# A change to a kernel

A Trainium2 kernel in raw Bass. Each change is traced through the code before it is run; then its result is given, and at the end why.

## The inputs

From the reference program:

~~~python
kernel_name = 'mk_seq_preln_d1_jaxref_r8_bb622b'
_drawn_inputs = setup_inputs
def setup_inputs(seed: int=0):
    np.random.seed(seed)
    _w = jnp.asarray
    def _L0_attn_setup():
        import jax, jax.numpy as jnp
        import numpy as np
        B, S, D, H = (4, 256, 128, 16)
        HD = D // H
        LN_EPS = 1e-05
        KERN_EPS = 1e-06
        def kernel_func(q, k):
            scores = jnp.einsum('bhqd,bhkd->bhqk', q, k) / jnp.sqrt(jnp.asarray(HD, q.dtype))
            w = jax.nn.relu(scores)
            return w / (jnp.sum(w, axis=-1, keepdims=True) + KERN_EPS)
        key = jax.random.key(seed)
        k1, k2, k3 = jax.random.split(key, 3)
        scale = 1.0 / np.sqrt(D)
        return {'x': jax.random.normal(k1, (B, S, D), dtype=jnp.float32), 'w_qkv': jax.random.normal(k2, (D, 3 * D), dtype=jnp.float32) * scale, 'w_out': jax.random.normal(k3, (D, D), dtype=jnp.float32) * scale, 'b_out': jnp.zeros((D,), dtype=jnp.float32), 'gamma': jnp.ones((D,), dtype=jnp.float32), 'beta': jnp.zeros((D,), dtype=jnp.float32)}
    _L0_attn_in = _L0_attn_setup()
    def _L0_ffn_setup():
        import jax, jax.numpy as jnp
        import numpy as np
        INPUT_SIZE = 128
        OUTPUT_SIZE = 128
        key = jax.random.key(seed)
        kx, kt, kp, ktn, kpn = jax.random.split(key, 5)
        x = jax.random.normal(kx, (8, 256, INPUT_SIZE), dtype=jnp.float32)
        theta = jax.random.normal(kt, (INPUT_SIZE, OUTPUT_SIZE), dtype=jnp.float32) * 0.02
        phi = jax.random.normal(kp, (INPUT_SIZE, OUTPUT_SIZE), dtype=jnp.float32) * 0.02
        theta_noise = jax.random.normal(ktn, (INPUT_SIZE, OUTPUT_SIZE), dtype=jnp.float32) * 0.01
        phi_noise = jax.random.normal(kpn, (INPUT_SIZE, OUTPUT_SIZE), dtype=jnp.float32) * 0.01
        return {'x': x, 'theta': theta, 'phi': phi, 'theta_noise': theta_noise, 'phi_noise': phi_noise}
    _L0_ffn_in = _L0_ffn_setup()
    _d = {'L0_attn_x': _L0_attn_in['x'], 'L0_attn_w_qkv': _L0_attn_in['w_qkv'], 'L0_attn_w_out': _L0_attn_in['w_out'], 'L0_attn_b_out': _L0_attn_in['b_out'], 'L0_attn_gamma': _L0_attn_in['gamma'], 'L0_attn_beta': _L0_attn_in['beta'], 'L0_ffn_theta': _L0_ffn_in['theta'], 'L0_ffn_phi': _L0_ffn_in['phi'], 'L0_ffn_theta_noise': _L0_ffn_in['theta_noise'], 'L0_ffn_phi_noise': _L0_ffn_in['phi_noise']}
    _x0 = _d['L0_attn_x']
    _d['L0_attn_x'] = jax.random.normal(jax.random.fold_in(jax.random.key(seed), 1), (1, 2048, 128), dtype=_x0.dtype)
    del _x0
    return _d
def setup_inputs(seed=0):
    import zlib
    import numpy as np
    out = dict(_drawn_inputs(seed))
    spreads = {'L0_attn_b_out': (0.0, 0.1), 'L0_attn_gamma': (1.0, 0.2), 'L0_attn_beta': (0.0, 0.1)}
    factors = {'L0_ffn_theta': 8.0, 'L0_ffn_theta_noise': 8.0}
    for name, (base, spread) in spreads.items():
        noise = np.random.default_rng([zlib.crc32(name.encode()), seed]).standard_normal(out[name].shape)
        drawn = base * np.exp(spread * noise) if base else spread * noise
        out[name] = jnp.asarray(drawn.astype(out[name].dtype))
    for name, factor in factors.items():
        out[name] = (out[name] * factor).astype(out[name].dtype)
    return out
~~~

## The kernel

This version passes the check below. Parts that the changes do not touch are left out, as marked.

~~~python
import math
from contextlib import ExitStack
import concourse.bass as bass
from concourse import mybir
F32 = mybir.dt.float32
F32R = mybir.dt.float32r
ALU = mybir.AluOpType
ACT = mybir.ActivationFunctionType
P = 128
S, D, H = 2048, 128, 16
HD = D // H
NT = S // P
TPC = 4
NC = NT // TPC
CW = TPC * P
G = 4
HPG = H // G
VW = 32
STEPS = G * NT
W_STEPS = 4
WARM_UP = 12
PSUM_PAIRS = 3
LN_EPS = 1e-5
DEN_EPS = 1e-6 * math.sqrt(HD)
TWO_PI = 2 * math.pi
ROUND = 1.5 * 2.0**23
TWO_PI_PARTS = (6.28125, 0.0019340515136718750, TWO_PI - 6.28125 - 0.0019340515136718750)
PI_BELOW = 3.1415925
NORM_SEQ = 2
POST_SEQ = 6
class Own:
    def __init__(self, engine, sem, base=0):
        self.engine, self.sem, self.base, self.n = engine, sem, base, 0
    def __call__(self, instruction):
        self.n += 1
        instruction.then_inc(self.sem, 1)
        self.engine.wait_ge(self.sem, self.base + self.n)
def block_kernel(nc, x, w_qkv, w_out, b_out, gamma, beta, theta, phi, theta_noise, phi_noise, out):
    x_v = x.rearrange("o (p t) d -> p (o t) d", p=P)
    out_v = out.rearrange("o (p t) d -> p (o t) d", p=P)
    ctx = ExitStack()
    with ctx:
        def sb(name, shape, dt=F32):
            return ctx.enter_context(nc.sbuf_tensor(name, shape, dt))
        def sem(name):
            return ctx.enter_context(nc.semaphore(name))
        ident = sb("ident", [P, P])
        x_sb = sb("x_sb", [P, NT, D])
        xn = sb("xn", [P, NT, D])
        x_beta = sb("x_beta", [P, NT, D])
# ... lines 51 to 53 left out
        wout_sb = sb("wout_sb", [P, D])
        bout_b = sb("bout_b", [P, D])
        gamma_b = sb("gamma_b", [P, D])
# ... lines 57 to 65 left out
        pv_sb = sb("pv_sb", [P, CW])
        den = sb("den", [P, TPC, HPG])
        o_sb = sb("o_sb", [P, TPC, D])
        oT = sb("oT", [P, CW])
        y = sb("y", [P, TPC, D])
        z = sb("z", [P, TPC, D])
        x1 = sb("x1", [P, TPC, D])
        x1n = sb("x1n", [P, TPC, D])
        x1T = sb("x1T", [P, CW])
        sq = sb("sq", [P, 2, CW])
        x2 = sb("x2", [P, TPC, D])
        angles = sb("angles", [P, 4, D])
        turns = sb("turns", [P, 2, D])
        ffn_w = sb("ffn_w", [P, 2, D])
        stats = sb("stats", [P, NT, 6])
# ... lines 81 to 83 left out
        stats_p = sb("stats_p", [P, TPC, 6])
        mv_p = sb("mv_p", [P, TPC, 2])
        iv_p = sb("iv_p", [P, TPC])
        spare = sb("spare", [P, 1])
        spare_act = sb("spare_act", [P, 1])
        rs_p = sb("rs_p", [P, TPC])
        sc = [ctx.enter_context(nc.psum_tensor(f"sc{i}", [P, 2, CW], F32)) for i in range(PSUM_PAIRS)]
        pv = [ctx.enter_context(nc.psum_tensor(f"pv{i}", [P, CW], F32)) for i in range(2)]
# ... lines 92 to 97 left out
        consts_loaded = sem("consts_loaded")
# ... lines 99 to 121 left out
        xb_ready = sem("xb_ready")
# ... lines 123 to 127 left out
        pv_done = sem("pv_done")
        pv_out = sem("pv_out")
        pvT_done = sem("pvT_done")
        norm_own = sem("norm_own")
        normed = sem("normed")
        oT_done = sem("oT_done")
        oT_ready = sem("oT_ready")
        proj_done = sem("proj_done")
        post_own = sem("post_own")
        y_ready = sem("y_ready")
        iv_ready = sem("iv_ready")
        rs_ready = sem("rs_ready")
        z_ready = sem("z_ready")
        z_own = sem("z_own")
        x1_ready = sem("x1_ready")
        x1n_ready = sem("x1n_ready")
        x1T_done = sem("x1T_done")
        x1T_ready = sem("x1T_ready")
        real_done = sem("real_done")
        imag_done = sem("imag_done")
        sq_ready = sem("sq_ready")
        sum_ready = sem("sum_ready")
        abs_ready = sem("abs_ready")
        x2_ready = sem("x2_ready")
        stored = sem("stored")
        def chunk(c):
            return bass.ds(c * TPC, TPC)
        def row(v, d):
            return v[:, :].unsqueeze(1).to_broadcast([P, d, D])
        with nc.Block() as block:
            @block.sync
            def _(sp):
# ... lines 160 to 173 left out
                def store(c):
                    sp.wait_ge(x2_ready, c + 1)
                    sp.dma_start(out_v[:, chunk(c), :], x2[:, :, :]).then_inc(stored, 16)
                def next_queries(c, g):
                    if isinstance(c, int):
                        sp.wait_ge(q_lo_ready, c + 2)
                    for s in scores:
                        sp.wait_ge(s, STEPS * c + NT * (g + 1))
                    replicate_q(c + 1, g)
# ... lines 183 to 206 left out
                with sp.Fori(1, NC - 1) as c:
                    next_queries(c, 0)
                    next_queries(c, 1)
                    store(c - 1)
                    next_queries(c, 2)
                    next_queries(c, 3)
                store(NC - 2)
                store(NC - 1)
                sp.wait_ge(stored, 16 * NC)
            @block.gpsimd
            def _(pool):
# ... lines 218 to 242 left out
                def post(c):
                    pool.wait_ge(z_ready, c + 1)
                    if not isinstance(c, int) or c > 0:
                        pool.wait_ge(x2_ready, c)
                    nc.gpsimd.tensor_tensor(y[:, :, :], z[:, :, :], row(gamma_b, TPC), ALU.mult).then_inc(z_own, 1)
                    pool.wait_ge(z_own, c + 1)
                    nc.gpsimd.tensor_tensor(x1[:, :, :], y[:, :, :], x_beta[:, chunk(c), :],
                                            ALU.add).then_inc(x1_ready, 1)
                    pool.wait_ge(sq_ready, 2 * c + 2)
                    nc.gpsimd.tensor_tensor(sq[:, 0, :], sq[:, 0, :], sq[:, 1, :], ALU.add).then_inc(sum_ready, 1)
                    pool.wait_ge(abs_ready, c + 1)
                    if not isinstance(c, int) or c > 0:
                        pool.wait_ge(stored, 16 * c)
                    nc.gpsimd.tensor_tensor(x2[:, :, :].rearrange("p t d -> p (t d)"), sq[:, 1, :],
                                            x1[:, :, :].rearrange("p t d -> p (t d)"),
                                            ALU.add).then_inc(x2_ready, 1)
                pool.wait_ge(xb_ready, 2 * NC)
                post(0)
                with pool.Fori(1, NC) as c:
                    post(c)
            @block.scalar
            def _(act):
                def root(c):
                    act.wait_ge(var_ready, c + 1)
                    nc.scalar.activation(rstd[:, chunk(c)], inv_var[:, chunk(c)], ACT.Sqrt).then_inc(rstd_ready, 1)
                def take_xT(c):
                    act.wait_ge(xT_done, c + 1)
                    nc.scalar.copy(xT[:, c * CW:(c + 1) * CW], xT_bank[c]).then_inc(xT_ready, 1)
# ... lines 271 to 273 left out
                def take_q(c):
                    act.wait_ge(q_done, c + 1)
                    nc.scalar.copy(q_hi[:, c * CW:(c + 1) * CW], q_bank[c]).then_inc(q_hi_ready, 1)
# ... lines 277 to 291 left out
                def relu_step(c, s):
                    act.wait_ge(scores[0], STEPS * c + s + 1)
                    nc.scalar.activation(w_buf[:, s % W_STEPS, 0:2, :], sc[2 * s % PSUM_PAIRS][:, :, :],
                                         ACT.Relu).then_inc(relu[0], 1)
                def take_pv(m):
                    act.wait_ge(pv_done, m + 1)
                    if not isinstance(m, int) or m > 0:
                        act.wait_ge(pvT_done, m)
                    nc.scalar.copy(pv_sb[:, :], pv[1 if take_pv.odd else 0][:, :]).then_inc(pv_out, 1)
                def trig():
                    act.wait_ge(angles_ready, 1)
                    nc.scalar.activation(ffn_w[:, :, :], angles[:, 0:2, :], ACT.Sin).then_inc(ffn_w_ready, 1)
                def sqrt_table():
                    nc.scalar.activation(spare_act[:, :], rstd[:, 0:1], ACT.Sqrt)
                def take_oT(j):
                    act.wait_ge(oT_done, j + 1)
                    nc.scalar.copy(oT[:, :], pv[1][:, :]).then_inc(oT_ready, 1)
                def post_root(j, n):
                    act.wait_ge(iv_ready, 2 * j + n + 1)
                    nc.scalar.activation(rs_p[:, :], iv_p[:, :], ACT.Sqrt).then_inc(rs_ready, 1)
                def take_x1T(j):
                    act.wait_ge(x1T_done, j + 1)
                    nc.scalar.copy(x1T[:, :], pv[0][:, :]).then_inc(x1T_ready, 1)
                def square(j, n):
                    act.wait_ge((real_done, imag_done)[n], j + 1)
                    if n == 0 and (not isinstance(j, int) or j > 0):
                        act.wait_ge(x2_ready, j)
                    nc.scalar.activation(sq[:, n, :], pv[0][:, :], ACT.Square).then_inc(sq_ready, 1)
                def magnitude(j):
                    act.wait_ge(sum_ready, j + 1)
                    nc.scalar.activation(sq[:, 1, :], sq[:, 0, :], ACT.Sqrt).then_inc(abs_ready, 1)
                def after_pass(j):
                    return [((0, 6), lambda: take_oT(j)), ((0, 11), lambda: post_root(j, 0)),
                            ((1, 3), lambda: post_root(j, 1)), ((1, 8), lambda: take_x1T(j)),
                            ((1, 10), lambda: square(j, 0)), ((1, 12), lambda: square(j, 1)),
                            ((1, 14), lambda: magnitude(j))]
                def run_pass(c, hooks):
                    for g in range(G):
                        for k in range(NT):
                            relu_step(c, NT * g + k)
                            if k == 1 and not (isinstance(c, int) and c == 0 and g == 0):
                                take_pv.odd = g % 2 == 0
                                take_pv(G * c + g - 1)
                            for at, hook in hooks:
                                if at == (g, k):
                                    hook()
# ... lines 338 to 343 left out
                take_pv.odd = True
                take_pv(G * NC - 1)
                for _, hook in after_pass(NC - 1):
                    hook()
            @block.vector
            def _(dve):
# ... lines 350 to 371 left out
                def take_k(c):
                    low_part(k_lo, k_hi, k_hi_ready, k_lo_ready, c, k_bank[c])
                def take_q(c):
                    low_part(q_lo, q_hi, q_hi_ready, q_lo_ready, c, q_bank[c])
# ... lines 376 to 386 left out
                def relu_step(c, s):
                    dve.wait_ge(scores[1], STEPS * c + s + 1)
                    nc.vector.tensor_scalar(w_buf[:, s % W_STEPS, 2:4, :], sc[(2 * s + 1) % PSUM_PAIRS][:, :, :],
                                            0.0, None, ALU.max).then_inc(relu[1], 1)
                def normalise(m, bank, g):
                    own = Own(dve, norm_own, NORM_SEQ * m)
                    pvT = bank[:, :].rearrange("p (t i v) -> p t i v", t=TPC, i=HPG)
                    dve.wait_ge(pvT_done, m + 1)
                    own(nc.vector.tensor_scalar_add(den[:, :, :], pvT[:, :, :, HD], DEN_EPS))
                    own(nc.vector.reciprocal(den[:, :, :], den[:, :, :]))
                    if g == 0 and not (isinstance(m, int) and m == 0):
                        dve.wait_ge(oT_done, m // G if isinstance(m, int) else normalise.chunk)
                    nc.vector.tensor_tensor(
                        o_sb[:, :, 32 * g:32 * g + 32].rearrange("p t (i d) -> p t i d", i=HPG),
                        pvT[:, :, :, 0:HD], den[:, :, :].unsqueeze(3).to_broadcast([P, TPC, HPG, HD]),
                        ALU.mult).then_inc(normed, 1)
# ... lines 403 to 413 left out
                    def subtract(part):
                        own(nc.vector.scalar_tensor_tensor(out=both, in0=turns[:, :, :], scalar=-part, in1=both,
                                                           op0=ALU.mult, op1=ALU.add))
# ... lines 417 to 422 left out
                class Post:
                    def __init__(self, j):
                        self.j = j
                        self.own = Own(dve, post_own, POST_SEQ * j)
                    def residual(self):
                        dve.wait_ge(proj_done, self.j + 1)
                        nc_y = nc.vector.tensor_tensor(y[:, :, :], pv[1][:, :].rearrange("p (t d) -> p t d", t=TPC),
                                                       xn[:, chunk(self.j), :], ALU.add)
                        nc_y.then_inc(y_ready, 1)
                        dve.wait_ge(y_ready, self.j + 1)
                    def stats(self, src):
                        for t in range(TPC):
                            last = nc.vector.bn_stats(stats_p[:, t, :], src[:, t, :])
                        self.own(last)
                    def second_stats(self):
                        dve.wait_ge(x1_ready, self.j + 1)
                        self.stats(x1)
                    def inverse(self):
                        nc.vector.memset(spare[:, :], 0.0)
                        for t in range(TPC):
                            last = nc.vector.bn_aggr(mv_p[:, t, :], stats_p[:, t, :])
                        self.own(last)
                        self.own(nc.vector.tensor_scalar_add(iv_p[:, :], mv_p[:, :, 1], LN_EPS))
                        nc.vector.reciprocal(iv_p[:, :], iv_p[:, :]).then_inc(iv_ready, 1)
                    def scale(self, dst, src, n, done, part):
                        if part == 0:
                            dve.wait_ge(rs_ready, 2 * self.j + n + 1)
                        for t in (2 * part, 2 * part + 1):
                            last = nc.vector.tensor_scalar(dst[:, t, :], src[:, t, :], mv_p[:, t, 0:1],
                                                           rs_p[:, t:t + 1], ALU.subtract, ALU.mult)
                        if part == 1:
                            last.then_inc(done, 1)
                def after_pass(j):
                    post = Post(j)
                    return [((0, 8), post.residual), ((0, 9), lambda: post.stats(y)), ((0, 10), post.inverse),
                            ((0, 12), lambda: post.scale(z, y, 0, z_ready, 0)),
                            ((0, 13), lambda: post.scale(z, y, 0, z_ready, 1)),
                            ((1, 1), post.second_stats), ((1, 2), post.inverse),
                            ((1, 5), lambda: post.scale(x1n, x1, 1, x1n_ready, 0)),
                            ((1, 6), lambda: post.scale(x1n, x1, 1, x1n_ready, 1))]
                def run_pass(c, hooks):
                    for g in range(G):
                        for k in range(NT):
                            relu_step(c, NT * g + k)
                            if k == 3 and not (isinstance(c, int) and c == 0 and g == 0):
                                normalise.chunk = c
                                normalise(G * c + g - 1, pv[(g + 1) % 2], (g - 1) % G)
                            for at, hook in hooks:
                                if at == (g, k):
                                    hook()
# ... lines 473 to 479 left out
                with dve.Fori(1, NC) as c:
                    run_pass(c, after_pass(c - 1))
                normalise(G * NC - 1, pv[1], G - 1)
                for _, hook in after_pass(NC - 1):
                    hook()
            @block.tensor
            def _(pe):
# ... lines 487 to 597 left out
                def transpose_tiles(bank, src, done):
                    for t in range(TPC):
                        last = nc.tensor.transpose(bank[:, t * P:(t + 1) * P], src(t), ident[:, :])
                    last.then_inc(done, 1)
                def transpose_pv(m, bank):
                    pe.wait_ge(pv_out, m + 1)
                    transpose_tiles(bank, lambda t: pv_sb[:, t * P:(t + 1) * P], pvT_done)
                def transpose_o(j):
                    pe.wait_ge(normed, G * j + G)
                    transpose_tiles(pv[1], lambda t: o_sb[:, t, :], oT_done)
                def project_out(j):
                    pe.wait_ge(oT_ready, j + 1)
                    for t in range(TPC):
                        last = nc.tensor.matmul(pv[1][:, t * P:(t + 1) * P], oT[:, t * P:(t + 1) * P], wout_sb[:, :],
                                                start=True, stop=True)
                    last.then_inc(proj_done, 1)
                def transpose_x1(j, last_chunk=False):
                    pe.wait_ge(x1n_ready, j + 1)
                    pe.wait_ge(normed, G * j + G + (0 if last_chunk else 1))
                    transpose_tiles(pv[0], lambda t: x1n[:, t, :], x1T_done)
                def ffn(j, n, done):
                    if n == 0:
                        pe.wait_ge(x1T_ready, j + 1)
                    else:
                        pe.wait_ge(sq_ready, 2 * j + 1)
                    for t in range(TPC):
                        last = nc.tensor.matmul(pv[0][:, t * P:(t + 1) * P], x1T[:, t * P:(t + 1) * P],
                                                ffn_w[:, n, :], start=True, stop=True)
                    last.then_inc(done, 1)
                def after_pass(j, last_chunk=False):
                    return [((0, 5), lambda: transpose_o(j)), ((0, 7), lambda: project_out(j)),
                            ((1, 7), lambda: transpose_x1(j, last_chunk)), ((1, 9), lambda: ffn(j, 0, real_done)),
                            ((1, 11), lambda: ffn(j, 1, imag_done))]
                def run_pass(c, hooks):
                    for s in range(STEPS):
                        score_step(c, s)
                        if s == 0:
                            if isinstance(c, int) and c == 0:
                                project_v(1)
                            else:
                                value_step(c - 1, STEPS - 1)
                            continue
                        g, k = divmod(s - 1, NT)
                        if k == 2 and not (isinstance(c, int) and c == 0 and g == 0):
                            transpose_pv(G * c + g - 1, pv[(g + 1) % 2])
                        for at, hook in hooks:
                            if at == (g, k):
                                hook()
                        value_step(c, s - 1)
# ... lines 647 to 655 left out
                transpose_pv(G * NC - 1, pv[1])
                for _, hook in after_pass(NC - 1, True):
                    hook()
_INS = ["x", "w_qkv", "w_out", "b_out", "gamma", "beta", "theta", "phi", "theta_noise", "phi_noise"]
def kernel(**inputs):
# ... lines 661 to 665 left out
    for name in _INS:
# ... lines 667 to 669 left out
        args.append(nc.dram_tensor(f"{name}_dram", a.shape, mybir.dt.from_np(a.dtype), kind="ExternalInput").ap())
    args.append(nc.dram_tensor("out_dram", (1, S, D), F32, kind="ExternalOutput").ap())
# ... lines 672 to 675 left out
~~~

## The check

Each version is built for the chip and then run in the instruction-level simulator with its race detector on. The run must end, and the outputs must be finite and agree with the reference within bounds. A version can fail by a data race, a semaphore race, a deadlock, NaN or inf, wrong values, a read of memory that it has not written, or a refusal by the build. The simulator fills memory that was never written with NaN and refuses most reads of bytes that still belong to an earlier tile.

## Change 1, to the kernel above

~~~diff
--- before.py
+++ after.py
@@ -27,14 +27,18 @@
 TWO_PI_PARTS = (6.28125, 0.0019340515136718750, TWO_PI - 6.28125 - 0.0019340515136718750)
 PI_BELOW = 3.1415925
 NORM_SEQ = 2
-POST_SEQ = 6
+POST_SEQ = 7
 class Own:
     def __init__(self, engine, sem, base=0):
         self.engine, self.sem, self.base, self.n = engine, sem, base, 0
-    def __call__(self, instruction):
+    def later(self, instruction):
         self.n += 1
         instruction.then_inc(self.sem, 1)
+    def wait(self):
         self.engine.wait_ge(self.sem, self.base + self.n)
+    def __call__(self, instruction):
+        self.later(instruction)
+        self.wait()
 def block_kernel(nc, x, w_qkv, w_out, b_out, gamma, beta, theta, phi, theta_noise, phi_noise, out):
     x_v = x.rearrange("o (p t) d -> p (o t) d", p=P)
     out_v = out.rearrange("o (p t) d -> p (o t) d", p=P)
@@ -68,11 +72,11 @@
         o_sb = sb("o_sb", [P, TPC, D])
         oT = sb("oT", [P, CW])
         y = sb("y", [P, TPC, D])
-        z = sb("z", [P, TPC, D])
         x1 = sb("x1", [P, TPC, D])
         x1n = sb("x1n", [P, TPC, D])
         x1T = sb("x1T", [P, CW])
-        sq = sb("sq", [P, 2, CW])
+        sq = sb("sq", [P, TPC, 2, D])
+        mag = sb("mag", [P, TPC, D])
         x2 = sb("x2", [P, TPC, D])
         angles = sb("angles", [P, 4, D])
         turns = sb("turns", [P, 2, D])
@@ -83,10 +87,10 @@
         rstd = sb("rstd", [P, NT])
         stats_p = sb("stats_p", [P, TPC, 6])
         mv_p = sb("mv_p", [P, TPC, 2])
-        iv_p = sb("iv_p", [P, TPC])
+        iv_p = sb("iv_p", [P, 2, TPC])
         spare = sb("spare", [P, 1])
         spare_act = sb("spare_act", [P, 1])
-        rs_p = sb("rs_p", [P, TPC])
+        rs_p = sb("rs_p", [P, 2, TPC])
         sc = [ctx.enter_context(nc.psum_tensor(f"sc{i}", [P, 2, CW], F32)) for i in range(PSUM_PAIRS)]
         pv = [ctx.enter_context(nc.psum_tensor(f"pv{i}", [P, CW], F32)) for i in range(2)]
         xT_bank = [sc[0][:, 0, :], sc[0][:, 1, :], pv[1][:, :], pv[1][:, :]]
@@ -133,25 +137,47 @@
         oT_done = sem("oT_done")
         oT_ready = sem("oT_ready")
         proj_done = sem("proj_done")
-        post_own = sem("post_own")
         y_ready = sem("y_ready")
-        iv_ready = sem("iv_ready")
-        rs_ready = sem("rs_ready")
-        z_ready = sem("z_ready")
-        z_own = sem("z_own")
+        post_own = [sem("post_own0"), sem("post_own1")]
+        iv_ready = [sem("iv_ready0"), sem("iv_ready1")]
+        rs_ready = [sem("rs_ready0"), sem("rs_ready1")]
         x1_ready = sem("x1_ready")
         x1n_ready = sem("x1n_ready")
         x1T_done = sem("x1T_done")
         x1T_ready = sem("x1T_ready")
-        real_done = sem("real_done")
-        imag_done = sem("imag_done")
+        ffn_done = sem("ffn_done")
         sq_ready = sem("sq_ready")
         sum_ready = sem("sum_ready")
-        abs_ready = sem("abs_ready")
+        mag_ready = sem("mag_ready")
         x2_ready = sem("x2_ready")
         stored = sem("stored")
         def chunk(c):
             return bass.ds(c * TPC, TPC)
+        class Part:
+            def __init__(self, j, half=None):
+                self.j, self.half = j, half
+                self.n = j if half is None else j + half
+                self.lo, self.tiles = (0, TPC) if half is None else (2 * half, 2)
+                self.own = (post_own[half or 0], POST_SEQ * (0 if half else j))
+                if half is None:
+                    self.o_bank = self.y_bank = pv[1]
+                    self.x1_bank = self.ffn_bank = pv[0]
+                else:
+                    self.pv_bank, self.o_bank = sc[half][:, 0, :], sc[half][:, 1, :]
+                    self.y_bank = sc[2][:, half, :]
+                    self.x1_bank, self.ffn_bank = self.pv_bank, self.o_bank
+            def sl(self):
+                return slice(self.lo, self.lo + self.tiles)
+            def cols(self):
+                return slice(self.lo * P, (self.lo + self.tiles) * P)
+            def all(self):
+                return range(self.lo, self.lo + self.tiles)
+            def rows(self):
+                return bass.ds(self.j * TPC + self.lo, self.tiles)
+            def pairs(self):
+                if self.half is None:
+                    return [(2 * self.j, 0), (2 * self.j + 1, 2)]
+                return [(2 * self.j + self.half, self.lo)]
         def row(v, d):
             return v[:, :].unsqueeze(1).to_broadcast([P, d, D])
         with nc.Block() as block:
@@ -171,9 +197,9 @@
                             k_rep[j:P:4, g, lo:lo + n].bitcast(F32),
                             src[32 * g:32 * g + 32, lo:lo + n].bitcast(F32),
                         ).then_inc(done, 16)
-                def store(c):
-                    sp.wait_ge(x2_ready, c + 1)
-                    sp.dma_start(out_v[:, chunk(c), :], x2[:, :, :]).then_inc(stored, 16)
+                def store(part):
+                    sp.wait_ge(x2_ready, part.n + 1)
+                    sp.dma_start(out_v[:, part.rows(), :], x2[:, part.sl(), :]).then_inc(stored, 16)
                 def next_queries(c, g):
                     if isinstance(c, int):
                         sp.wait_ge(q_lo_ready, c + 2)
@@ -207,12 +233,13 @@
                 with sp.Fori(1, NC - 1) as c:
                     next_queries(c, 0)
                     next_queries(c, 1)
-                    store(c - 1)
+                    store(Part(c - 1))
                     next_queries(c, 2)
                     next_queries(c, 3)
-                store(NC - 2)
-                store(NC - 1)
-                sp.wait_ge(stored, 16 * NC)
+                store(Part(NC - 2))
+                store(Part(NC - 1, 0))
+                store(Part(NC - 1, 1))
+                sp.wait_ge(stored, 16 * (NC + 1))
             @block.gpsimd
             def _(pool):
                 nc.gpsimd.memset(ident[:, :], 0.0).then_inc(ident_zero, 1)
@@ -240,26 +267,18 @@
                                             ALU.add).then_inc(xb_ready, 1)
                     nc.gpsimd.tensor_tensor(x_beta[:, chunk(c), :], x_sb[:, chunk(c), :], row(beta_b, TPC),
                                             ALU.add).then_inc(xb_ready, 1)
-                def post(c):
-                    pool.wait_ge(z_ready, c + 1)
-                    if not isinstance(c, int) or c > 0:
-                        pool.wait_ge(x2_ready, c)
-                    nc.gpsimd.tensor_tensor(y[:, :, :], z[:, :, :], row(gamma_b, TPC), ALU.mult).then_inc(z_own, 1)
-                    pool.wait_ge(z_own, c + 1)
-                    nc.gpsimd.tensor_tensor(x1[:, :, :], y[:, :, :], x_beta[:, chunk(c), :],
-                                            ALU.add).then_inc(x1_ready, 1)
-                    pool.wait_ge(sq_ready, 2 * c + 2)
-                    nc.gpsimd.tensor_tensor(sq[:, 0, :], sq[:, 0, :], sq[:, 1, :], ALU.add).then_inc(sum_ready, 1)
-                    pool.wait_ge(abs_ready, c + 1)
-                    if not isinstance(c, int) or c > 0:
-                        pool.wait_ge(stored, 16 * c)
-                    nc.gpsimd.tensor_tensor(x2[:, :, :].rearrange("p t d -> p (t d)"), sq[:, 1, :],
-                                            x1[:, :, :].rearrange("p t d -> p (t d)"),
-                                            ALU.add).then_inc(x2_ready, 1)
-                pool.wait_ge(xb_ready, 2 * NC)
-                post(0)
-                with pool.Fori(1, NC) as c:
-                    post(c)
+                def finish(part):
+                    for n, t in part.pairs():
+                        pool.wait_ge(sq_ready, n + 1)
+                        nc.gpsimd.tensor_tensor(mag[:, t:t + 2, :], sq[:, t:t + 2, 0, :], sq[:, t:t + 2, 1, :],
+                                                ALU.add).then_inc(sum_ready, 1)
+                    pool.wait_ge(mag_ready, part.n + 1)
+                    nc.gpsimd.tensor_tensor(x2[:, :, :], mag[:, :, :], x1[:, :, :], ALU.add).then_inc(x2_ready, 1)
+                finish(Part(0))
+                with pool.Fori(1, NC - 1) as c:
+                    pool.wait_ge(x2_ready, c)
+                    pool.wait_ge(stored, 16 * c)
+                    finish(Part(c))
             @block.scalar
             def _(act):
                 def root(c):
@@ -293,45 +312,46 @@
                     act.wait_ge(scores[0], STEPS * c + s + 1)
                     nc.scalar.activation(w_buf[:, s % W_STEPS, 0:2, :], sc[2 * s % PSUM_PAIRS][:, :, :],
                                          ACT.Relu).then_inc(relu[0], 1)
-                def take_pv(m):
+                def take_pv(m, bank):
                     act.wait_ge(pv_done, m + 1)
                     if not isinstance(m, int) or m > 0:
                         act.wait_ge(pvT_done, m)
-                    nc.scalar.copy(pv_sb[:, :], pv[1 if take_pv.odd else 0][:, :]).then_inc(pv_out, 1)
+                    nc.scalar.copy(pv_sb[:, :], bank[:, :]).then_inc(pv_out, 1)
                 def trig():
                     act.wait_ge(angles_ready, 1)
                     nc.scalar.activation(ffn_w[:, :, :], angles[:, 0:2, :], ACT.Sin).then_inc(ffn_w_ready, 1)
                 def sqrt_table():
                     nc.scalar.activation(spare_act[:, :], rstd[:, 0:1], ACT.Sqrt)
-                def take_oT(j):
-                    act.wait_ge(oT_done, j + 1)
-                    nc.scalar.copy(oT[:, :], pv[1][:, :]).then_inc(oT_ready, 1)
-                def post_root(j, n):
-                    act.wait_ge(iv_ready, 2 * j + n + 1)
-                    nc.scalar.activation(rs_p[:, :], iv_p[:, :], ACT.Sqrt).then_inc(rs_ready, 1)
-                def take_x1T(j):
-                    act.wait_ge(x1T_done, j + 1)
-                    nc.scalar.copy(x1T[:, :], pv[0][:, :]).then_inc(x1T_ready, 1)
-                def square(j, n):
-                    act.wait_ge((real_done, imag_done)[n], j + 1)
-                    if n == 0 and (not isinstance(j, int) or j > 0):
-                        act.wait_ge(x2_ready, j)
-                    nc.scalar.activation(sq[:, n, :], pv[0][:, :], ACT.Square).then_inc(sq_ready, 1)
-                def magnitude(j):
-                    act.wait_ge(sum_ready, j + 1)
-                    nc.scalar.activation(sq[:, 1, :], sq[:, 0, :], ACT.Sqrt).then_inc(abs_ready, 1)
+                def take_oT(part):
+                    act.wait_ge(oT_done, part.n + 1)
+                    nc.scalar.copy(oT[:, part.cols()], part.o_bank[:, 0:part.tiles * P]).then_inc(oT_ready, 1)
+                def post_root(part, norm):
+                    act.wait_ge(iv_ready[norm], part.n + 1)
+                    nc.scalar.activation(rs_p[:, norm, part.sl()], iv_p[:, norm, part.sl()],
+                                         ACT.Sqrt).then_inc(rs_ready[norm], 1)
+                def take_x1T(part):
+                    act.wait_ge(x1T_done, part.n + 1)
+                    nc.scalar.copy(x1T[:, part.cols()], part.x1_bank[:, 0:part.tiles * P]).then_inc(x1T_ready, 1)
+                def square(part, pair):
+                    n, t = part.pairs()[pair]
+                    act.wait_ge(ffn_done, n + 1)
+                    nc.scalar.activation(sq[:, t:t + 2, :, :].rearrange("p t c d -> p (t c d)"),
+                                         part.ffn_bank[:, :], ACT.Square).then_inc(sq_ready, 1)
+                def magnitude(part):
+                    act.wait_ge(sum_ready, part.pairs()[-1][0] + 1)
+                    nc.scalar.activation(mag[:, part.sl(), :], mag[:, part.sl(), :], ACT.Sqrt).then_inc(mag_ready, 1)
                 def after_pass(j):
-                    return [((0, 6), lambda: take_oT(j)), ((0, 11), lambda: post_root(j, 0)),
-                            ((1, 3), lambda: post_root(j, 1)), ((1, 8), lambda: take_x1T(j)),
-                            ((1, 10), lambda: square(j, 0)), ((1, 12), lambda: square(j, 1)),
-                            ((1, 14), lambda: magnitude(j))]
+                    part = Part(j)
+                    return [((0, 6), lambda: take_oT(part)), ((0, 12), lambda: post_root(part, 0)),
+                            ((1, 3), lambda: post_root(part, 1)), ((1, 8), lambda: take_x1T(part)),
+                            ((1, 10), lambda: square(part, 0)), ((1, 12), lambda: square(part, 1)),
+                            ((1, 14), lambda: magnitude(part))]
                 def run_pass(c, hooks):
                     for g in range(G):
                         for k in range(NT):
                             relu_step(c, NT * g + k)
                             if k == 1 and not (isinstance(c, int) and c == 0 and g == 0):
-                                take_pv.odd = g % 2 == 0
-                                take_pv(G * c + g - 1)
+                                take_pv(G * c + g - 1, pv[(g + 1) % 2])
                             for at, hook in hooks:
                                 if at == (g, k):
                                     hook()
@@ -341,10 +361,15 @@
                              ((3, 8), lambda: take_q(3)), ((2, 12), trig), ((3, 3), sqrt_table)])
                 with act.Fori(1, NC) as c:
                     run_pass(c, after_pass(c - 1))
-                take_pv.odd = True
-                take_pv(G * NC - 1)
-                for _, hook in after_pass(NC - 1):
-                    hook()
+                halves = [Part(NC - 1, 0), Part(NC - 1, 1)]
+                act.wait_ge(pv_done, G * NC)
+                act.wait_ge(pvT_done, G * NC - 1)
+                for part in halves:
+                    nc.scalar.copy(pv_sb[:, part.cols()], pv[1][:, part.cols()]).then_inc(pv_out, 1)
+                for stage in (take_oT, lambda p: post_root(p, 0), lambda p: post_root(p, 1), take_x1T,
+                              lambda p: square(p, 0), magnitude):
+                    for part in halves:
+                        stage(part)
             @block.vector
             def _(dve):
                 own = Own(dve, ln_own)
@@ -388,17 +413,18 @@
                     dve.wait_ge(scores[1], STEPS * c + s + 1)
                     nc.vector.tensor_scalar(w_buf[:, s % W_STEPS, 2:4, :], sc[(2 * s + 1) % PSUM_PAIRS][:, :, :],
                                             0.0, None, ALU.max).then_inc(relu[1], 1)
-                def normalise(m, bank, g):
+                def normalise(m, bank, g, tiles=slice(0, TPC), c=None):
                     own = Own(dve, norm_own, NORM_SEQ * m)
-                    pvT = bank[:, :].rearrange("p (t i v) -> p t i v", t=TPC, i=HPG)
+                    n = tiles.stop - tiles.start
+                    pvT = bank[:, 0:n * P].rearrange("p (t i v) -> p t i v", t=n, i=HPG)
                     dve.wait_ge(pvT_done, m + 1)
-                    own(nc.vector.tensor_scalar_add(den[:, :, :], pvT[:, :, :, HD], DEN_EPS))
-                    own(nc.vector.reciprocal(den[:, :, :], den[:, :, :]))
-                    if g == 0 and not (isinstance(m, int) and m == 0):
-                        dve.wait_ge(oT_done, m // G if isinstance(m, int) else normalise.chunk)
+                    own(nc.vector.tensor_scalar_add(den[:, tiles, :], pvT[:, :, :, HD], DEN_EPS))
+                    own(nc.vector.reciprocal(den[:, tiles, :], den[:, tiles, :]))
+                    if g == 0 and not isinstance(c, int):
+                        dve.wait_ge(oT_done, c)
                     nc.vector.tensor_tensor(
-                        o_sb[:, :, 32 * g:32 * g + 32].rearrange("p t (i d) -> p t i d", i=HPG),
-                        pvT[:, :, :, 0:HD], den[:, :, :].unsqueeze(3).to_broadcast([P, TPC, HPG, HD]),
+                        o_sb[:, tiles, 32 * g:32 * g + 32].rearrange("p t (i d) -> p t i d", i=HPG),
+                        pvT[:, :, :, 0:HD], den[:, tiles, :].unsqueeze(3).to_broadcast([P, n, HPG, HD]),
                         ALU.mult).then_inc(normed, 1)
                 def trig_angles(own):
                     both = angles[:, 0:2, :]
@@ -420,53 +446,62 @@
                                                 ALU.max).then_inc(angles_ready, 1)
                     return [add_noise, in_turns, whole_turns,
                             *(lambda part=part: subtract(part) for part in TWO_PI_PARTS), clamp]
-                class Post:
-                    def __init__(self, j):
-                        self.j = j
-                        self.own = Own(dve, post_own, POST_SEQ * j)
-                    def residual(self):
-                        dve.wait_ge(proj_done, self.j + 1)
-                        nc_y = nc.vector.tensor_tensor(y[:, :, :], pv[1][:, :].rearrange("p (t d) -> p t d", t=TPC),
-                                                       xn[:, chunk(self.j), :], ALU.add)
-                        nc_y.then_inc(y_ready, 1)
-                        dve.wait_ge(y_ready, self.j + 1)
-                    def stats(self, src):
-                        for t in range(TPC):
-                            last = nc.vector.bn_stats(stats_p[:, t, :], src[:, t, :])
-                        self.own(last)
-                    def second_stats(self):
-                        dve.wait_ge(x1_ready, self.j + 1)
-                        self.stats(x1)
-                    def inverse(self):
-                        nc.vector.memset(spare[:, :], 0.0)
-                        for t in range(TPC):
-                            last = nc.vector.bn_aggr(mv_p[:, t, :], stats_p[:, t, :])
-                        self.own(last)
-                        self.own(nc.vector.tensor_scalar_add(iv_p[:, :], mv_p[:, :, 1], LN_EPS))
-                        nc.vector.reciprocal(iv_p[:, :], iv_p[:, :]).then_inc(iv_ready, 1)
-                    def scale(self, dst, src, n, done, part):
-                        if part == 0:
-                            dve.wait_ge(rs_ready, 2 * self.j + n + 1)
-                        for t in (2 * part, 2 * part + 1):
-                            last = nc.vector.tensor_scalar(dst[:, t, :], src[:, t, :], mv_p[:, t, 0:1],
-                                                           rs_p[:, t:t + 1], ALU.subtract, ALU.mult)
-                        if part == 1:
-                            last.then_inc(done, 1)
+                def residual(part):
+                    dve.wait_ge(proj_done, part.n + 1)
+                    nc.vector.tensor_tensor(
+                        y[:, part.sl(), :],
+                        part.y_bank[:, 0:part.tiles * P].rearrange("p (t d) -> p t d", t=part.tiles),
+                        xn[:, part.rows(), :], ALU.add).then_inc(y_ready, 1)
+                    dve.wait_ge(y_ready, part.n + 1)
+                def post_stats(part, src):
+                    for t in part.all():
+                        last = nc.vector.bn_stats(stats_p[:, t, :], src[:, t, :])
+                    part.chain(last)
+                def post_inverse(part, norm):
+                    nc.vector.memset(spare[:, :], 0.0)
+                    for t in part.all():
+                        last = nc.vector.bn_aggr(mv_p[:, t, :], stats_p[:, t, :])
+                    part.chain(last)
+                    part.chain(nc.vector.tensor_scalar_add(iv_p[:, norm, part.sl()], mv_p[:, part.sl(), 1], LN_EPS))
+                    nc.vector.reciprocal(iv_p[:, norm, part.sl()],
+                                         iv_p[:, norm, part.sl()]).then_inc(iv_ready[norm], 1)
+                def times_gamma(part):
+                    for t in part.all():
+                        last = nc.vector.scalar_tensor_tensor(out=y[:, t, :], in0=y[:, t, :], scalar=mv_p[:, t, 0:1],
+                                                              in1=gamma_b[:, :], op0=ALU.subtract, op1=ALU.mult)
+                    part.chain.later(last)
+                def first_residual(part):
+                    dve.wait_ge(rs_ready[0], part.n + 1)
+                    part.chain.wait()
+                    for t in part.all():
+                        last = nc.vector.scalar_tensor_tensor(
+                            out=x1[:, t, :], in0=y[:, t, :], scalar=rs_p[:, 0, t:t + 1],
+                            in1=x_beta[:, bass.ds(part.j * TPC + t, 1), :].rearrange("p o d -> p (o d)"),
+                            op0=ALU.mult, op1=ALU.add)
+                    last.then_inc(x1_ready, 1)
+                    dve.wait_ge(x1_ready, part.n + 1)
+                def normalise_x1(part):
+                    dve.wait_ge(rs_ready[1], part.n + 1)
+                    for t in part.all():
+                        last = nc.vector.tensor_scalar(x1n[:, t, :], x1[:, t, :], mv_p[:, t, 0:1],
+                                                       rs_p[:, 1, t:t + 1], ALU.subtract, ALU.mult)
+                    last.then_inc(x1n_ready, 1)
+                def start_chain(part):
+                    part.chain = Own(dve, *part.own)
+                    return part
                 def after_pass(j):
-                    post = Post(j)
-                    return [((0, 8), post.residual), ((0, 9), lambda: post.stats(y)), ((0, 10), post.inverse),
-                            ((0, 12), lambda: post.scale(z, y, 0, z_ready, 0)),
-                            ((0, 13), lambda: post.scale(z, y, 0, z_ready, 1)),
-                            ((1, 1), post.second_stats), ((1, 2), post.inverse),
-                            ((1, 5), lambda: post.scale(x1n, x1, 1, x1n_ready, 0)),
-                            ((1, 6), lambda: post.scale(x1n, x1, 1, x1n_ready, 1))]
+                    part = start_chain(Part(j))
+                    return [((0, 8), lambda: residual(part)), ((0, 9), lambda: post_stats(part, y)),
+                            ((0, 10), lambda: post_inverse(part, 0)), ((0, 11), lambda: times_gamma(part)),
+                            ((0, 13), lambda: first_residual(part)), ((0, 14), lambda: post_stats(part, x1)),
+                            ((1, 1), lambda: post_inverse(part, 1)), ((1, 5), lambda: normalise_x1(part)),
+                            ((3, 0), lambda: dve.wait_ge(x2_ready, part.n + 1))]
                 def run_pass(c, hooks):
                     for g in range(G):
                         for k in range(NT):
                             relu_step(c, NT * g + k)
                             if k == 3 and not (isinstance(c, int) and c == 0 and g == 0):
-                                normalise.chunk = c
-                                normalise(G * c + g - 1, pv[(g + 1) % 2], (g - 1) % G)
+                                normalise(G * c + g - 1, pv[(g + 1) % 2], (g - 1) % G, c=c)
                             for at, hook in hooks:
                                 if at == (g, k):
                                     hook()
@@ -477,11 +512,30 @@
                          + [((1 + n // 8, 9 + n % 8 if n < 7 else n - 7), part)
                             for n, part in enumerate(trig_angles(own))])
                 dve.wait_ge(xb_ready, 2 * NC)
+                dve.wait_ge(consts_loaded, 64)
                 with dve.Fori(1, NC) as c:
                     run_pass(c, after_pass(c - 1))
-                normalise(G * NC - 1, pv[1], G - 1)
-                for _, hook in after_pass(NC - 1):
-                    hook()
+                halves = [start_chain(Part(NC - 1, 0)), start_chain(Part(NC - 1, 1))]
+                def tail_sum(part):
+                    dve.wait_ge(sq_ready, part.pairs()[0][0] + 1)
+                    nc.vector.tensor_tensor(mag[:, part.sl(), :], sq[:, part.sl(), 0, :], sq[:, part.sl(), 1, :],
+                                            ALU.add).then_inc(sum_ready, 1)
+                def tail_finish(part):
+                    dve.wait_ge(mag_ready, part.n + 1)
+                    nc.vector.tensor_tensor(x2[:, part.sl(), :], mag[:, part.sl(), :], x1[:, part.sl(), :],
+                                            ALU.add).then_inc(x2_ready, 1)
+                for part in halves:
+                    normalise(G * NC - 1 + part.half, part.pv_bank, G - 1, part.sl())
+                for stage in (residual, lambda p: post_stats(p, y), lambda p: post_inverse(p, 0), times_gamma,
+                              first_residual, lambda p: post_stats(p, x1), lambda p: post_inverse(p, 1),
+                              normalise_x1):
+                    for part in halves:
+                        stage(part)
+                dve.wait_ge(x2_ready, NC - 1)
+                dve.wait_ge(stored, 16 * (NC - 1))
+                for stage in (tail_sum, tail_finish):
+                    for part in halves:
+                        stage(part)
             @block.tensor
             def _(pe):
                 def transpose_x(c):
@@ -595,39 +649,43 @@
                                                 w_buf[:, s % W_STEPS, i, :], start=(k == 0), stop=(k == NT - 1))
                     if k == NT - 1:
                         last.then_inc(pv_done, 1)
-                def transpose_tiles(bank, src, done):
-                    for t in range(TPC):
-                        last = nc.tensor.transpose(bank[:, t * P:(t + 1) * P], src(t), ident[:, :])
+                def transpose_tiles(bank, src, tiles, done):
+                    for n, t in enumerate(tiles):
+                        last = nc.tensor.transpose(bank[:, n * P:(n + 1) * P], src(t), ident[:, :])
                     last.then_inc(done, 1)
-                def transpose_pv(m, bank):
+                def transpose_pv(m, bank, tiles=range(TPC)):
                     pe.wait_ge(pv_out, m + 1)
-                    transpose_tiles(bank, lambda t: pv_sb[:, t * P:(t + 1) * P], pvT_done)
-                def transpose_o(j):
-                    pe.wait_ge(normed, G * j + G)
-                    transpose_tiles(pv[1], lambda t: o_sb[:, t, :], oT_done)
-                def project_out(j):
-                    pe.wait_ge(oT_ready, j + 1)
-                    for t in range(TPC):
-                        last = nc.tensor.matmul(pv[1][:, t * P:(t + 1) * P], oT[:, t * P:(t + 1) * P], wout_sb[:, :],
-                                                start=True, stop=True)
+                    transpose_tiles(bank, lambda t: pv_sb[:, t * P:(t + 1) * P], tiles, pvT_done)
+                def transpose_o(part):
+                    pe.wait_ge(normed, G * part.j + G + (part.half or 0))
+                    transpose_tiles(part.o_bank, lambda t: o_sb[:, t, :], part.all(), oT_done)
+                def project_out(part):
+                    pe.wait_ge(oT_ready, part.n + 1)
+                    for n, t in enumerate(part.all()):
+                        last = nc.tensor.matmul(part.y_bank[:, n * P:(n + 1) * P], oT[:, t * P:(t + 1) * P],
+                                                wout_sb[:, :], start=True, stop=True)
                     last.then_inc(proj_done, 1)
-                def transpose_x1(j, last_chunk=False):
-                    pe.wait_ge(x1n_ready, j + 1)
-                    pe.wait_ge(normed, G * j + G + (0 if last_chunk else 1))
-                    transpose_tiles(pv[0], lambda t: x1n[:, t, :], x1T_done)
-                def ffn(j, n, done):
-                    if n == 0:
-                        pe.wait_ge(x1T_ready, j + 1)
+                def transpose_x1(part):
+                    pe.wait_ge(x1n_ready, part.n + 1)
+                    if part.half is None:
+                        pe.wait_ge(normed, G * part.j + G + 1)
+                    transpose_tiles(part.x1_bank, lambda t: x1n[:, t, :], part.all(), x1T_done)
+                def ffn(part, pair):
+                    n, t = part.pairs()[pair]
+                    if pair == 0:
+                        pe.wait_ge(x1T_ready, part.n + 1)
                     else:
-                        pe.wait_ge(sq_ready, 2 * j + 1)
-                    for t in range(TPC):
-                        last = nc.tensor.matmul(pv[0][:, t * P:(t + 1) * P], x1T[:, t * P:(t + 1) * P],
-                                                ffn_w[:, n, :], start=True, stop=True)
-                    last.then_inc(done, 1)
-                def after_pass(j, last_chunk=False):
-                    return [((0, 5), lambda: transpose_o(j)), ((0, 7), lambda: project_out(j)),
-                            ((1, 7), lambda: transpose_x1(j, last_chunk)), ((1, 9), lambda: ffn(j, 0, real_done)),
-                            ((1, 11), lambda: ffn(j, 1, imag_done))]
+                        pe.wait_ge(sq_ready, n)
+                    for i in range(2):
+                        last = nc.tensor.matmul(part.ffn_bank[:, i * 2 * D:(i + 1) * 2 * D],
+                                                x1T[:, (t + i) * P:(t + i + 1) * P],
+                                                ffn_w[:, :, :].rearrange("p c d -> p (c d)"), start=True, stop=True)
+                    last.then_inc(ffn_done, 1)
+                def after_pass(j):
+                    part = Part(j)
+                    return [((0, 5), lambda: transpose_o(part)), ((0, 7), lambda: project_out(part)),
+                            ((1, 7), lambda: transpose_x1(part)), ((1, 9), lambda: ffn(part, 0)),
+                            ((1, 11), lambda: ffn(part, 1))]
                 def run_pass(c, hooks):
                     for s in range(STEPS):
                         score_step(c, s)
@@ -653,9 +711,12 @@
                 with pe.Fori(1, NC) as c:
                     run_pass(c, after_pass(c - 1))
                 value_step(NC - 1, STEPS - 1)
-                transpose_pv(G * NC - 1, pv[1])
-                for _, hook in after_pass(NC - 1, True):
-                    hook()
+                halves = [Part(NC - 1, 0), Part(NC - 1, 1)]
+                for part in halves:
+                    transpose_pv(G * NC - 1 + part.half, part.pv_bank, part.all())
+                for stage in (transpose_o, project_out, transpose_x1, lambda p: ffn(p, 0)):
+                    for part in halves:
+                        stage(part)
 _INS = ["x", "w_qkv", "w_out", "b_out", "gamma", "beta", "theta", "phi", "theta_noise", "phi_noise"]
 def kernel(**inputs):
     import numpy as np
~~~

### Trace

1. Hunks in order.
- `POST_SEQ` goes 6 to 7; `Own` is split into `later` and `wait`.
- Buffers: `z` goes, `mag` comes, `sq` becomes [P, 4, 2, 128], `iv_p` and `rs_p` become [P, 2, 4].
- Semaphores: `z_ready`, `z_own`, `real_done`, `imag_done`, `abs_ready` go. `ffn_done` and `mag_ready` come; `post_own`, `iv_ready`, `rs_ready` become pairs.
- `Part` carries chunk, half, banks and counts.
- SP: the last chunk is stored in two halves, final wait 16*5.
- Pool: `finish` for chunks 0 to 2 only.
- Scalar: hooks take a part; a split tail.
- Vector: gamma and residual move here, a new `x2_ready` wait at (3, 0), a split tail.
- PE: ffn computes two tiles by 256 columns; the tail uses the `sc` banks.

2. Space and names. `z` freed 2048 bytes and `mag` takes 2048. `sq` was 2*512*4 = 4096 and is 4*2*128*4 = 4096. `iv_p` and `rs_p` add 32 bytes together. Eight semaphores go and eight come. Nothing grows worth summing.

3. `Own` counts per part: `post_stats` 1, `post_inverse` 2, `times_gamma` 1 through `later`, `post_stats` 1, `post_inverse` 2, total 7, equal to `POST_SEQ`. Chunks 0, 1, 2 bring `post_own[0]` to 21. `Part(3, 0)` has base 7*3 = 21. `Part(3, 1)` uses `post_own[1]`, base 0, since `0 if half else j` gives 0 for half 1. The counts agree.

4. Vector chain in the loop. Does `times_gamma` overwrite `y` under a reader? `post_stats` waited on its last `bn_stats`, and `mv_p` was waited on in `post_inverse`. `first_residual` does `part.chain.wait()` before reading `y`, which closes the same-engine read-after-write that the Trainium skill's Vector page warns about. `x1` is followed by `dve.wait_ge(x1_ready, part.n + 1)` before its stats. The second `bn_aggr` rewrites `mv_p` after `times_gamma` was waited on; `first_residual` does not read `mv_p`. `rs_p` and `iv_p` have separate rows for the two norms, so no row is shared between them. The algebra is (y - mean)*gamma, then times rs, plus `x_beta`: the old result in another order.

5. Who wrote `gamma_b` and `x_beta` for this engine? `dve.wait_ge(xb_ready, 2 * NC)` covers 8 increments, two per chunk. `dve.wait_ge(consts_loaded, 64)` matches four loads of 16, if those are the wout, bout, gamma and beta loads; the loads are left out, so whether the total is exactly 64 cannot be read here.

6. Buffer reuse across chunks. `x1` is read by the Pool x2 add and next written by `first_residual` in the next pass. In pass c the (3, 0) hook waits `x2_ready >= c`; pass 1 waits 1, pass 2 waits 2, pass 3 waits 3. Each such count follows the Pool add of chunk c-1, which follows magnitude, square, ffn and x1n reads. So `x1`, `x1n`, `rs_p[1]` and `mv_p` are all free.
`mag`: Pool waits `x2_ready >= c` before its next sum. `sq`: Scalar waited `sum_ready >= 2j+2` in `magnitude` before the next chunk's square. `x2`: Pool waits `stored >= 16c`.
`oT` and `x1T` are rewritten after later PE results (`ffn_done`) were waited on.

7. Can the (3, 0) wait close a cycle? In pass 3 it needs Pool `finish(2)`, which needs `stored >= 32`: stores of 0 and 1. Store 1 is issued by SP iteration 2, after `next_queries(2, 1)`, waiting scores of pass 2 only, and `x2_ready >= 2`, met in pass 2. `finish(2)` also needs Scalar's hook at (1, 14) of pass 3, before group 3. In pass 1 `finish(Part(0))` has no store wait. No cycle. The other new order, Vector at (0, 13) waiting Scalar's (0, 12), which waits Vector's (0, 10), moves forward too.

8. Pool removed its `xb_ready` wait; `finish` reads only `sq`, `mag`, `x1`. `x1` is ordered through x1n_ready, x1T_done, ffn_done and `sq_ready`.

9. ffn shapes. Two matmuls of N = 256 fill 512 fp32 columns, one bank. Each `start=True` clears bits and not data, by the Trainium skill's PSUM page, and nothing accumulates. `square` reads the 512 columns into `sq[:, t:t+2, :, :]`, contiguous 2*2*128, in order tile, component. For pair 1, PE waits `sq_ready >= n` = 2j+1 before overwriting `pv[0]`. After both pairs the count is 2j+2, as before. The waits in `value_step` are left out; counts of `y_ready` and `sq_ready` in the loop are unchanged.

10. Tail counts. Scalar waits `pv_done >= 16`, `pvT_done >= 15`, then increments `pv_out` to 16 and 17. PE waits m+1 = 16 and 17. `pvT_done` reaches 16, 17, matching `normalise` at m = 15, 16. `norm_own` bases are 30 and 32, after 15 earlier calls of 2. `normed` is 16 and 17, matching `G*3+G+half`. `oT_done`, `proj_done`, `y_ready`, `x1_ready`, `x1n_ready`, `x1T_ready` run 4, 5. `ffn_done` and `sq_ready` run 7, 8.

11. Tail banks. `sc[0]` and `sc[1]` hold step 63 scores, `sc[2]` step 62 on Vector (125 % 3 = 2). Does PE overwrite them before the relus read? The step 63 value product needs `w_buf` from both engines; the wait is in `value_step`, left out, but `pv_done` 16 presupposes it. Half h uses `sc[h]` bank 0 for pvT and later x1T, bank 1 for oT and later ffn; y goes to `sc[2]` bank h. Vector reads `sc[0]` bank 0 while PE writes `sc[1]`, different banks. Reuse of bank 0 follows `normed` through the whole chain; reuse of bank 1 by ffn follows `oT_ready`. No collision.

12. Mixed incrementers in the tail: `x2_ready` is raised by Pool to 3, then by Vector to 4, 5. `sum_ready` is raised by Pool to 6, then by Vector to 7, 8. Vector first waits `x2_ready >= NC - 1`, which follows all Pool work, and `stored >= 48`. So no wait can be met by the wrong increment. Scalar waits sum 7, 8; Vector waits `mag_ready` 4, 5. SP stores rows 12-13 and 14-15, then waits 80 for five stores.

13. Tail order across engines: each engine goes stage by stage, half 0 then half 1. Vector's `normalise_x1` needs Scalar's second roots, which need only earlier Vector stages; `tail_sum` needs squares, which precede `magnitude` in Scalar's list. It drains.

14. `normalise` in the loop: `c` is an expression, so at g == 0 `oT_done >= c` is waited, the previous chunk's transpose. In pass 0 `c` is the int 0 and there was no earlier chunk. The tail has g = 3, no wait needed.

15. Weighing: no fault found. The riskiest new access is Vector's write of `x1` against Pool's read, closed by `dve.wait_ge(x2_ready, part.n + 1)` at (3, 0), with the split tail in the `sc` banks next. The remaining doubt is the unseen total of `consts_loaded` and the waits in `value_step`. The forecast is a pass.

Verdict before the run: it passes the check (chance of passing: 88 in 100).

### Result

The version passed the check.

## Why change 1 passed

A near version failed with a data race:

~~~text
RaceCondition: Single-core race (core 0)
WRITE(x1) without proper synchronization with prior op READ(x1) which is Pool instruction #31, but this WRITE is only synchronized with Pool instructions through #30.
Prior Instruction I-274 :  PL TensorTensor wait:S[mag_ready]>=1 out=[dt.float32@x2_set:[[512, 128], [1, 512]]] in=[dt.float32@mag_set:[[512, 128], [1, 512]], dt.float32@x1_set:[[512, 128], [1, 512]]] op=AluOpType.add  update:S[x2_ready]++1
[cut]
~~~

From that version to this one:

~~~diff
--- before.py
+++ after.py
@@ -495,5 +495,6 @@
                             ((0, 10), lambda: post_inverse(part, 0)), ((0, 11), lambda: times_gamma(part)),
                             ((0, 13), lambda: first_residual(part)), ((0, 14), lambda: post_stats(part, x1)),
-                            ((1, 1), lambda: post_inverse(part, 1)), ((1, 5), lambda: normalise_x1(part))]
+                            ((1, 1), lambda: post_inverse(part, 1)), ((1, 5), lambda: normalise_x1(part)),
+                            ((3, 0), lambda: dve.wait_ge(x2_ready, part.n + 1))]
                 def run_pass(c, hooks):
                     for g in range(G):
~~~

The riskiest place is the reuse of `x1`. The old kernel let Pool both write `x1` and read it for `x2`, and from chunk 1 on `post` ran `pool.wait_ge(x2_ready, c)` before it wrote `x1`. The change moves the write to Vector, in `first_residual`, while Pool's `finish` still reads `x1` as its last instruction. A Vector wait on Pool's completion is therefore needed before the next chunk's write.

The hook `((3, 0), lambda: dve.wait_ge(x2_ready, part.n + 1))` supplies it. With j = c-1, passes 1, 2 and 3 wait for 1, 2 and 3. Each wait stands before the next `first_residual`, including the first one of the tail.

The near version lacks only that line. Its message names Pool's add with `wait:S[mag_ready]>=1` and `update:S[x2_ready]++1`, that is, `finish(Part(0))` reading `x1`. The racing write is ordered only through Pool instruction #30, likely the preceding sum, seen through `sum_ready` and Scalar. The write is not named by id; it is likely `first_residual` of the second loop pass. The rule comes from the message: a write must be ordered after a prior read on another engine, and an order after that engine's earlier instruction is not enough.

The trace in hindsight. The forecast was right, and its reasons are sound. Step 6 decided it: it followed `x1` from Pool's add to the next `first_residual` and gave the counts 1, 2, 3. Step 7 rightly showed that this wait closes no cycle, and step 15 named the same line as the riskiest access. Steps 5 and 11 rested on left-out lines, the `consts_loaded` total and the waits in `value_step`; the pass settles that neither the wait for 64 nor the tail's use of the `sc` banks fails under the checker. What a chip does was not run.

To carry over. When a buffer's writer moves to another engine while its last reader stays, check that a wait of the new writer proves that last read itself complete, in every pass and before the tail. A wait that proves only the reader engine's earlier instruction leaves the race open.
